# A change to a kernel

A Trainium2 kernel in raw Bass. Each change is traced through the code before it is run; then its result is given, and at the end why.

## The inputs

The reference program's inputs, by name, type and shape:

~~~text
L0_attn_x: float32 [16, 512, 128]
L0_attn_context: float32 [2, 256, 128]
L0_attn_Wqkvu: float32 [512, 128]
L0_attn_bqkvu: float32 [512]
L0_attn_Wout: float32 [128, 128]
L0_attn_bout: float32 [128]
L0_attn_theta: float32 [16, 1, 8]
L0_attn_ln_w: float32 [128]
L0_attn_ln_b: float32 [128]
L0_ffn_gate_weight: float32 [16, 128]
L0_ffn_We_gate: float32 [16, 128, 64]
L0_ffn_We_up: float32 [16, 128, 64]
L0_ffn_We_down: float32 [16, 64, 128]
L0_ffn_Ws_gate: float32 [128, 128]
L0_ffn_Ws_up: float32 [128, 128]
L0_ffn_Ws_down: float32 [128, 128]
L1_attn_ln_scale: float32 [128]
L1_attn_ln_bias: float32 [128]
L1_attn_wq: float32 [128, 128]
L1_attn_wk: float32 [128, 128]
L1_attn_wv: float32 [128, 128]
L1_ffn_w1: float32 [128, 512]
L1_ffn_b1: float32 [512]
L1_ffn_w2: float32 [512, 128]
L1_ffn_b2: float32 [128]
~~~

## The kernel

This version passes the check below. Parts that the changes do not touch are left out, as marked.

~~~python
from contextlib import ExitStack
import numpy as np
import concourse.bass as bass
from concourse import mybir
F32 = mybir.dt.float32
F32R = mybir.dt.float32r
ALU = mybir.AluOpType
ACT = mybir.ActivationFunctionType
AX = mybir.AxisListType
P = 128
NB = 16
N = 512
T = N // P
D = 128
H, DH = 16, 8
E = 16
I_E = 64
TE = E * I_E // P
NT = TE + 1
FT = 4
GRP = 4
HG = H // GRP
# ... lines 23 to 29 left out
    def __init__(self, sem, per, pre=0):
        self.sem, self.per, self.pre = sem, per, pre
    def at(self, i, n):
        return i * self.per + (self.pre + n)
class Chain:
    def __init__(self, eng, sem):
        self.eng, self.sem, self.n = eng, sem, 0
    def step(self, ins):
        ins.then_inc(self.sem, 1)
        self.n += 1
    def settle(self, but=0):
        self.eng.wait_ge(self.sem, self.n - but)
MAX_ROW = 3 * DH
ATT, MLP = "att", "mlp"
SIDE = [ATT, MLP, ATT, MLP]
SIDE_BATCH = [0, 1, 1, 0]
MAIN_BATCH = [1, 1, 0, 0]
NM = len(SIDE)
# ... lines 48 to 59 stand in the diff
            return ctx.enter_context(nc.sbuf_tensor(name, shape, dt))
        def ps(name, shape):
            return ctx.enter_context(nc.psum_tensor(name, shape, F32))
        def sig(name, per, pre=0):
            return Signal(ctx.enter_context(nc.semaphore(name)), per, pre)
# ... lines 65 to 88 left out
        hit = sb("hit", [P, T, E])
        first = sb("first", [P, T, E])
        second = sb("second", [P, T, E])
        rest = sb("rest", [P, T, E])
        share = sb("share", [P, T, E])
        m1 = sb("m1", [P, T, 1])
# ... lines 95 to 105 stand in the diff
        kc = sb("kc", [P, 2, T, D])
        qa = sb("qa", [P, T, P])
# ... lines 108 to 116 left out
        on = sb("on", [P, T, D])
        og = sb("og", [P, T, D])
# ... lines 119 to 126 stand in the diff
        x_loaded = [sig(f"x_loaded{p}", 16) for p in range(2)]
        stored = [sig(f"stored{p}", 16, 16) for p in range(2)]
        mv_ready = sig("mv_ready", NM, 1)
        rstd_ready = sig("rstd_ready", NM, 1)
        z_ready = sig("z_ready", NM, 1)
        zT_ready = sig("zT_ready", NM, 1)
# ... lines 133 to 136 left out
        lg_ready = sig("lg_ready", NM, 1)
        score_ready = sig("score_ready", NM, 1)
        comb_ready = sig("comb_ready", NM, 1)
        combT_ready = sig("combT_ready", NM, 1)
        cT_ready = sig("cT_ready", NM, 1)
        gate_ready = sig("gate_ready", NT * NM, NT)
# ... lines 143 to 149 stand in the diff
        side_done = sig("side_done", NM, 1)
        smv_ready = sig("smv_ready", NM)
        srstd_ready = sig("srstd_ready", NM)
        sz_ready = sig("sz_ready", NM)
        szT_ready = sig("szT_ready", NM)
        xhs_ready = sig("xhs_ready", NM)
        xls_ready = sig("xls_ready", NM)
        xb_ready = sig("xb_ready", NM)
# ... lines 158 to 172 left out
        mv2_ready = sig("mv2_ready", N_ATT)
        rstd2_ready = sig("rstd2_ready", N_ATT)
# ... lines 175 to 186 stand in the diff
        @block.sync
        def _(sp):
            for p in range(2):
                sp.dma_start(xin[p][:], xd[p]).then_inc(x_loaded[p].sem, 16)
            for p in range(2):
                sp.dma_start(xo[p][:, 0, :], ident_dram).then_inc(stored[p].sem, 16)
            def store(i, m):
                p = SIDE_BATCH[m]
                sp.wait_ge(side_done.sem, side_done.at(i, m + 1))
                sp.dma_start(md[i * 2 + (PAD - p)], xo[p][:]).then_inc(stored[p].sem, 16)
            def load(i, m, batch):
# ... lines 198 to 216 stand in the diff
                sp.wait_ge(x_loaded[p].sem, 16 * (turns + 1 - p))
                sp.wait_ge(stored[p].sem, 16 * (turns + 1 + p))
        @block.gpsimd
        def _(pool):
# ... lines 221 to 226 left out
            def scale_offset(scale, off, tmp, mean_var, ready, value, done):
# ... lines 228 to 234 left out
                nc.gpsimd.tensor_scalar(off[:], off[:], -1.0, None, ALU.mult).then_inc(done.sem, 1)
            def main_normalise(q, i):
                rsqrt(rstd[:, :, 0], vpe, mv, mv_ready, mv_ready.at(i, q + 1), rstd_ready)
                pool.wait_ge(rstd_ready.sem, rstd_ready.at(i, q + 1))
                own.step(nc.gpsimd.tensor_tensor(z[:], source(q)[:], mv[:, :, 0:1].broadcast_to([P, T, D]),
# ... lines 240 to 247 stand in the diff
            main_normalise(-1, 0)
# ... lines 249 to 256 stand in the diff
                        nc.gpsimd.tensor_tensor(kc[:, 1], kvu[:, :, 0:D], w["sin_t"][:],
                                                ALU.mult).then_inc(ks_ready.sem, 1)
                        pool.wait_ge(qa_ready.sem, qa_ready.at(i, a + 1))
                        own.step(nc.gpsimd.tensor_tensor(qc[:, 0], qa[:], w["cos_c"][:], ALU.mult))
                        nc.gpsimd.tensor_tensor(qc[:, 1], qa[:], w["sin_c"][:], ALU.mult).then_inc(qc_ready.sem, 1)
                        pool.wait_ge(kvu_out.sem, kvu_out.at(i, T * (a + 1)))
                        own.step(nc.gpsimd.tensor_tensor(uw[:], kvu[:, :, 2 * D:], w["lnw"][:], ALU.mult))
                        own.step(nc.gpsimd.tensor_tensor(ub[:], kvu[:, :, 2 * D:], w["lnb"][:], ALU.mult))
                        scale_offset(rstd2, off2, vpe2, mv2, mv2_ready, mv2_ready.at(i, a + 1), rstd2_ready)
                        pool.wait_ge(on_ready.sem, on_ready.at(i, a + 1))
# ... lines 267 to 273 stand in the diff
                act.wait_ge(zT_ready.sem, zT_ready.at(i, q + 1))
                nc.scalar.activation(xh[q % 2][:], Z[:], ACT.Copy).then_inc(xh_ready.sem, 1)
            def logits_half(q, i):
                act.wait_ge(logits_ready.sem, logits_ready.at(i, q + 1))
                nc.scalar.activation(lb[:], Z[:, :, E:2 * E], ACT.Copy).then_inc(lb_ready.sem, 1)
# ... lines 279 to 284 stand in the diff
                                               scale=scale[:, t:t + 1])
                return ins
# ... lines 287 to 292 left out
            def side_high(i, k):
                act.wait_ge(szT_ready.sem, szT_ready.at(i, k + 1))
                nc.scalar.activation(xhs[:], S[0][:], ACT.Copy).then_inc(xhs_ready.sem, 1)
            def hidden(m, k, i):
                act.wait_ge(hid_mm.sem, hid_mm.at(i, FT * nth(m) + k + 1))
                nc.scalar.activation(hs[k % 2][:], S[1][:], ACT.Relu,
                                     bias=w["b1"][:, k:k + 1]).then_inc(hid_ready.sem, 1)
            def slot(m, i, side, prepare):
# ... lines 301 to 317 stand in the diff
                        a = nth(m)
                        if n == 4:
                            act.wait_ge(kvu_out.sem, kvu_out.at(i, T * (a + 1)))
                            nc.scalar.activation(kvu[:, :, 0:D], kvu[:, :, 0:D], ACT.Silu).then_inc(ka_ready.sem, 1)
                            act.wait_ge(q_mm.sem, q_mm.at(i, a + 1))
                            nc.scalar.activation(qa[:], S[1][:], ACT.Silu, bias=w["bq"][:]).then_inc(qa_ready.sem, 1)
                        if n == 7:
                            out_normalise(a, i)
                    elif side == MLP:
# ... lines 327 to 341 stand in the diff
                    slot(m, i, SIDE[m], True)
            slot(0, turns, None, False)
            side_normalise(1, turns, 0)
            side_high(turns, 0)
            for k in range(FT):
                hidden(1, k, turns)
        @block.vector
        def _(dve):
            own = Chain(dve, dve_own)
            def step(ins):
                own.step(ins)
            def parts(src, st):
                for t in range(T):
                    ins = nc.vector.bn_stats(st[:, t], src[:, t])
                step(ins)
            def total(st, m, done):
                own.settle()
                nc.vector.memset(nudge[:], 0.0)
                for t in range(T):
                    ins = nc.vector.bn_aggr(m[:, t], st[:, t])
                ins.then_inc(done.sem, 1)
            def statistics(src, st, m, done):
                parts(src, st)
                total(st, m, done)
            def main_stats(q, i):
                if q % 2 == 1:
                    p = MAIN_BATCH[q]
                    dve.wait_ge(x_loaded[p].sem, x_loaded[p].at(i, 32 if q == 3 else 16))
                elif q == 0:
                    dve.wait_ge(main_done.sem, main_done.at(i, -1))
                else:
                    dve.wait_ge(side_done.sem, side_done.at(i, q - 1))
                statistics(source(q), stats, mv, mv_ready)
            def main_low(q, i):
                dve.wait_ge(xh_ready.sem, xh_ready.at(i, q + 1))
                nc.vector.tensor_tensor(xl[q % 2][:], Z[:], xh[q % 2][:], ALU.subtract).then_inc(xl_ready.sem, 1)
            def logits(q, i):
                dve.wait_ge(lb_ready.sem, lb_ready.at(i, q + 1))
                nc.vector.tensor_tensor(lg[:], Z[:, :, 0:E], lb[:], ALU.add).then_inc(lg_ready.sem, 1)
# ... lines 381 to 403 left out
            def routing_next(q, i):
# ... lines 405 to 418 left out
                step(nc.vector.tensor_tensor(share[:], sc[:], wide(den), ALU.mult))
            def routing_weights(q, i):
# ... lines 421 to 450 stand in the diff
                                               op0=ALU.mult, op1=ALU.add).then_inc(main_done.sem, 1)
            def side_parts(m, i):
                dve.wait_ge(main_done.sem, main_done.at(i, m))
                parts(xw[SIDE_BATCH[m]], stats_s)
            def side_low(i, k):
                dve.wait_ge(xhs_ready.sem, xhs_ready.at(i, k + 1))
                nc.vector.tensor_tensor(xls[:], S[0][:], xhs[:], ALU.subtract).then_inc(xls_ready.sem, 1)
            def mlp_residual(p, i):
                dve.wait_ge(stored[p].sem, stored[p].at(i, 0))
                nc.vector.scalar_tensor_tensor(out=xo[p][:], in0=S[0][:], scalar=0.5, in1=xb[:],
                                               op0=ALU.mult, op1=ALU.add).then_inc(side_done.sem, 1)
            def side_residual(m, i):
                p = SIDE_BATCH[m]
                dve.wait_ge(side_mm.sem, side_mm.at(i, m + 1))
                dve.wait_ge(xb_ready.sem, xb_ready.at(i, m + 1))
# ... lines 466 to 469 left out
            def last_residual():
                dve.wait_ge(side_mm.sem, side_mm.at(turns, 1))
                dve.wait_ge(xb_ready.sem, xb_ready.at(turns, 1))
# ... lines 473 to 478 left out
            def turn_keys(a, i):
                dve.wait_ge(ka_ready.sem, ka_ready.at(i, a + 1))
                nc.vector.tensor_tensor(kc[:, 0], kvu[:, :, 0:D], w["cos_t"][:], ALU.mult).then_inc(kc_ready.sem, 1)
            def mask_heads(a, i):
                dve.wait_ge(kv_mm.sem, kv_mm.at(i, a + 1))
                nc.vector.tensor_tensor(kvm[:], S[0][:, 0:2], w["heads"][:], ALU.mult).then_inc(kvm_ready.sem, 1)
# ... lines 485 to 487 left out
            def slot(m, i, side, before, prepare):
                a, steps = nth(m), PREPARE[side or MLP]
                if side:
                    side_parts(m, i)
                for n in range(NT):
# ... lines 493 to 495 left out
                    if n == 0:
                        if side:
                            total(stats_s, mv_s, smv_ready)
                        if before == MLP:
                            side_residual(NM - 1 if m == 0 else m - 1, i - 1 if m == 0 else i)
                    else:
# ... lines 502 to 507 stand in the diff
                        if n == 3:
                            kvu_bias(a, (0, 1), i)
# ... lines 510 to 512 left out
                        if n == 6:
                            out_stats(a, i)
# ... lines 515 to 522 stand in the diff
                            routing_scores(m + 1, i)
                        if n == steps["best"]:
                            routing_best(m + 1, i)
                        if n == steps["next"]:
# ... lines 527 to 535 stand in the diff
            slot(-1, 0, None, None, True)
            for i in range(turns):
                for m in range(NM):
                    slot(m, i, SIDE[m], SIDE[m - 1] if i + m > 0 else None, True)
            slot(0, turns, None, MLP, False)
            dve.wait_ge(main_done.sem, main_done.at(turns, 1))
            statistics(xw[SIDE_BATCH[1]], stats_s, mv_s, smv_ready)
            side_low(turns, 0)
            last_residual()
        @block.tensor
        def _(pe):
            def flat(t):
# ... lines 548 to 553 stand in the diff
            def logits(q, i):
                pe.wait_ge(xl_ready.sem, xl_ready.at(i, q + 1))
                for t in range(T):
                    pe.matmul(Z[:, t, 0:2 * E], xh[q % 2][:, t], w["router"][:], start=True, stop=False,
                              skip_group_check=True)
                    mm = pe.matmul(Z[:, t, 0:2 * E], xl[q % 2][:, t], w["router"][:], start=False, stop=True,
                                   skip_group_check=True)
                mm.then_inc(logits_ready.sem, 1)
            def product(bank, wh, wl, high, low):
                pe.matmul(flat(bank), wh, flat(high), start=True, stop=False)
                pe.matmul(flat(bank), wl, flat(high), start=False, stop=False)
                return pe.matmul(flat(bank), wh, flat(low), start=False, stop=True)
            def down(bank, hid, wd, first):
                for t in range(T):
                    mm = pe.matmul(bank[:, t], hid[:, t], wd, start=(first and t == 0), stop=True,
                                   skip_group_check=True)
                return mm
            def moe_down(m, n, i):
                if n == 0:
                    pe.wait_ge(main_done.sem, main_done.at(i, m))
                    pe.wait_ge(up_used.sem, up_used.at(i, NT * m + 1))
# ... lines 575 to 594 stand in the diff
                for t in range(T):
                    mm = pe.transpose(S[0][:, t], zs[:, t], w["ident"][:])
                mm.then_inc(szT_ready.sem, 1)
            def side_input(i, k):
                pe.wait_ge(xls_ready.sem, xls_ready.at(i, k + 1))
            def hidden(m, k, i):
                if k > 0:
                    pe.wait_ge(hid_ready.sem, hid_ready.at(i, FT * nth(m) + k))
                product(S[1], w["w1h"][:, k], w["w1l"][:, k], xhs, xls).then_inc(hid_mm.sem, 1)
            def mlp_down(m, k, i):
                pe.wait_ge(hid_ready.sem, hid_ready.at(i, FT * nth(m) + k + 1))
                mm = down(S[0], hs[k % 2], w["w2"][:, k], k == 0)
                if k == FT - 1:
                    mm.then_inc(side_mm.sem, 1)
# ... lines 609 to 617 left out
            def queries(a, i):
                pe.wait_ge(kvu_out.sem, kvu_out.at(i, T * a + 3))
                product(S[1], w["wqh"][:], w["wql"][:], xhs, xls).then_inc(q_mm.sem, 1)
            def keys_values(a, i):
                pe.wait_ge(kc_ready.sem, kc_ready.at(i, a + 1))
                pe.wait_ge(ks_ready.sem, ks_ready.at(i, a + 1))
                for c in range(2):
                    for t in range(T):
                        mm = pe.matmul(S[0][:, c], kc[:, c, t], kvu[:, t, D:2 * D], start=(t == 0),
                                       stop=(t == T - 1), skip_group_check=True)
                mm.then_inc(kv_mm.sem, 1)
            def attend(a, i):
                pe.wait_ge(qc_ready.sem, qc_ready.at(i, a + 1))
                pe.wait_ge(kvm_ready.sem, kvm_ready.at(i, a + 1))
                for t in range(T):
                    for c in range(2):
                        mm = pe.matmul(S[1][:, t], qc[:, c, t], kvm[:, c], start=(c == 0), stop=(c == 1),
                                       skip_group_check=True)
                mm.then_inc(o_mm.sem, 1)
            def out_transposes(a, i):
                pe.wait_ge(og_ready.sem, og_ready.at(i, a + 1))
                for t in range(T):
                    mm = pe.transpose(S[0][:, t], og[:, t], w["ident"][:])
                mm.then_inc(oT_mm.sem, 1)
            def slot(m, i, side, prepare):
                g0, a, steps = NT * m, nth(m), PREPARE[side or MLP]
                high, low = xh[m % 2], xl[m % 2]
                pe.wait_ge(xl_ready.sem, xl_ready.at(i, m + 1))
                for n in range(NT):
# ... lines 647 to 666 stand in the diff
                        if n == 3:
                            kvu_product(m, (0, 1), i)
# ... lines 669 to 677 left out
                    if prepare and n == steps["transpose"]:
                        main_transposes(m + 1, i)
                    if prepare and n == steps["logits"]:
# ... lines 681 to 686 stand in the diff
                        if n == 5:
                            keys_values(a, i)
# ... lines 689 to 694 stand in the diff
                    slot(m, i, SIDE[m], True)
            slot(0, turns, None, False)
            side_transposes(turns, 0)
            side_input(turns, 0)
# ... lines 699 to 723 left out
def build_back(nc, weights, mid_dram, out_dram, staged_dram, tail_dram, batches):
    w = weights
    with ExitStack() as ctx:
        def sb(name, shape, dt=F32):
            return ctx.enter_context(nc.sbuf_tensor("b_" + name, shape, dt))
        def ps(name, shape=(P, T, P)):
            return ctx.enter_context(nc.psum_tensor("b_" + name, list(shape), F32))
        def sig(name, per):
            return Signal(ctx.enter_context(nc.semaphore("b_" + name)), per)
# ... lines 733 to 761 left out
        PV = ps("PV")
# ... lines 763 to 781 left out
        preset = ctx.enter_context(nc.semaphore("b_preset"))
# ... lines 783 to 788 left out
        dve_own = ctx.enter_context(nc.semaphore("b_dve_own"))
        pool_own = ctx.enter_context(nc.semaphore("b_pool_own"))
        md = mid_dram.rearrange("b (p t) d -> b p t d", p=P)
        od = out_dram.rearrange("b (p t) d -> b p t d", p=P)
        class Batch:
# ... lines 794 to 803 left out
            def number(self):
                return self.turn * 2 + self.off
            def at(self, signal, n):
                return self.turn * (2 * signal.per) + (self.off * signal.per + n)
# ... lines 808 to 822 left out
        def _(sp):
# ... lines 824 to 826 left out
            def stage_batch(B):
                if not B.exists:
                    return
                sp.wait_ge(khi_ready.sem, B.at(khi_ready, 1))
# ... lines 831 to 833 left out
                sp.wait_ge(klo_ready.sem, B.at(klo_ready, 1))
                stage(B, 0, klo, 2)
                sp.wait_ge(qhi_ready.sem, B.at(qhi_ready, 1))
                stage(B, 1, qhi, 0)
                stage(B, 1, qhi, 2)
                sp.wait_ge(qlo_ready.sem, B.at(qlo_ready, 1))
                stage(B, 1, qlo, 1)
                if B.first:
                    sp.wait_ge(preset, 64)
            def free_strips(B, g):
                if not B.first:
                    sp.wait_ge(made["st"].sem, B.at(made["st"], HG * T * (g + 1) - UNITS))
# ... lines 846 to 854 left out
            def shift(C, g):
                if not C.exists:
                    return
                sp.wait_ge(used["nm"].sem, C.at(used["nm"], g + 1))
# ... lines 859 to 861 left out
            def batch_steps(B):
                nxt, prv, ahead = B + 1, B + -1, B + 2
                if ahead.exists:
                    if B.exists:
                        sp.wait_ge(xx_ready.sem, B.at(xx_ready, 1))
                    p = ahead.parity
                    sp.dma_start(x[p][:], md[ahead.number + PAD]).then_inc(loaded[p].sem, 16)
# ... lines 869 to 872 left out
                if nxt.exists:
                    sp.wait_ge(staged.sem, nxt.at(staged, 16 * 6))
# ... lines 875 to 879 left out
                if prv.exists:
                    p = prv.parity
                    sp.wait_ge(used["y"].sem, prv.at(used["y"], 2))
                    sp.dma_start(od[prv.number], res[p][:]).then_inc(stored[p].sem, 16)
            for p in range(2):
                for which in range(2):
                    sp.dma_start(staged_dram[p, which][:, MAX_ROW:, :], tail_dram[which]).then_inc(preset, 16)
            program(batch_steps)
            for p in range(2):
                sp.wait_ge(stored[p].sem, 16 * (batches // 2))
        @block.gpsimd
        def _(pool):
# ... lines 892 to 906 left out
            def low_part(lo, whole, hi, name, done, C):
                pool.wait_ge(used[name].sem, C.at(used[name], 1))
                nc.gpsimd.tensor_tensor(lo[:], whole[:], hi[:], ALU.subtract).then_inc(done.sem, 1)
# ... lines 910 to 1011 left out
        def _(dve):
# ... lines 1013 to 1017 left out
            def total(k):
# ... lines 1019 to 1021 left out
                for t in range(T):
                    ins = nc.vector.bn_aggr(mv[:, t], st[:, t])
                ins.then_inc(mv_ready[k].sem, 1)
            def small(B, rel, name, n):
# ... lines 1026 to 1030 left out
                if name == "xt":
                    dve.wait_ge(xh_ready.sem, C.at(xh_ready, 1))
                    nc.vector.tensor_tensor(xl[:], m[:], xh[:], ALU.subtract).then_inc(used["xt"].sem, 1)
                elif name == "ot":
# ... lines 1035 to 1042 left out
                    nc.vector.tensor_tensor(
                        osum[:, :, n * HG * DH:(n + 1) * HG * DH].rearrange("p t (j e) -> p t j e", j=HG),
                        o[:, :, :, 0:DH], rden[:].broadcast_to([P, T, HG, DH]), ALU.mult).then_inc(used["ot"].sem, 1)
                elif name == "y":
# ... lines 1047 to 1051 left out
                    nc.vector.scalar_tensor_tensor(out=res[p][:, half], in0=m[:, 0:2], scalar=0.5, in1=xfb[:, half],
                                                   op0=ALU.mult, op1=ALU.add).then_inc(used["y"].sem, 1)
            def side(B, k):
# ... lines 1055 to 1111 left out
        def _(pe):
            def flat(t):
                return t[:].rearrange("p a b -> p (a b)")
            def product(bank, wh, wl, a, b):
                pe.matmul(flat(bank), wh, flat(a), start=True, stop=False)
                pe.matmul(flat(bank), wl, flat(a), start=False, stop=False)
                return pe.matmul(flat(bank), wh, flat(b), start=False, stop=True)
# ... lines 1119 to 1130 left out
            def small(B, rel, name, n):
# ... lines 1132 to 1139 left out
                if name in ("kp", "qp"):
                    pe.wait_ge(used["xt"].sem, C.at(used["xt"], 1))
                    r = "wk" if name == "kp" else "wq1"
                    mm = product(m, w[r + "h"][:], w[r + "l"][:], xh, xl)
                elif name == "xt":
                    pe.wait_ge(xn_ready.sem, C.at(xn_ready, 1))
                    for t in range(T):
                        mm = pe.transpose(m[:, t], xn[:, t], w["ident"][:])
                elif name == "ft":
                    pe.wait_ge(zf_ready.sem, C.at(zf_ready, 1))
                    for t in range(T):
                        mm = pe.transpose(m[:, t], zf[:, t], w["ident"][:])
                elif name == "v":
                    pe.wait_ge(used["xt"].sem, C.at(used["xt"], 1))
                    for t in range(T):
                        pe.matmul(m[:, t], xh[:, t], w["wvh"][:], start=True, stop=False, skip_group_check=True)
                        pe.matmul(m[:, t], xh[:, t], w["wvl"][:], start=False, stop=False, skip_group_check=True)
                        mm = pe.matmul(m[:, t], xl[:, t], w["wvh"][:], start=False, stop=True,
                                       skip_group_check=True)
                elif name == "nm":
                    pe.wait_ge(used["mx"].sem, C.at(used["mx"], (n + 1) * HG * T))
                    mm = pe.transpose(m[0:32, 0], nm[n % 2][:], w["ident"][:])
                elif name == "ot":
                    pe.wait_ge(pv_out.sem, C.at(pv_out, n + 1))
                    for t in range(T):
                        mm = pe.transpose(m[:, t], oTs[n % 2][:, t], w["ident"][:])
                elif name == "y":
                    pe.wait_ge(used["g"].sem, C.at(used["g"], FT))
                    for t in range(2):
                        for f in range(FT):
                            mm = pe.matmul(m[:, t], hid[f][:, 2 * n + t], w["w2"][:, f], start=(f == 0),
                                           stop=(f == FT - 1), skip_group_check=True)
                else:
                    pe.wait_ge(fl_ready.sem, C.at(fl_ready, 1))
                    mm = product(m, w["w1h"][:, n], w["w1l"][:, n], fh, fl)
                mm.then_inc(made[name].sem, 1)
            def scores(B, k, j):
# ... lines 1177 to 1196 left out
            def weighted(B, k):
# ... lines 1198 to 1206 left out
                for j in range(HG):
                    mm = pe.matmul(flat(PV)[rows_of(j)], va[B.parity][:, kt, g * HG + j], pr[k % 2][:, j],
                                   start=(kt == 0), stop=(kt == T - 1), skip_group_check=True)
                mm.then_inc(pv_mm.sem, 1)
# ... lines 1211 to 1225 left out
def build_weights(nc, front, back, a):
    w, wanted = {}, {}
    def sb(name, shape, dt=F32):
        wanted[name] = (shape, dt)
# ... lines 1230 to 1250 left out
    parts = {
        "router": (None, None),
        "wg": [P, NT, P], "wu": [P, NT, P], "wq": [P, P], "wkvu": [P, 3 * D], "w1": [P, FT, P],
# ... lines 1254 to 1260 stand in the diff
            sb(name + "l", shape, F32R)
    for name in ("cos_t", "sin_t", "cos_c", "sin_c"):
        sb(name, [P, T, P])
    for scope, keep in ((back, True), (front, False)):
        for name, (shape, dt) in wanted.items():
            if (name in BACK_WEIGHTS) == keep:
                w[name] = scope.enter_context(nc.sbuf_tensor("w_" + name, shape, dt))
    with ExitStack() as tmp:
        def scratch(name, shape, dt=F32):
# ... lines 1270 to 1276 stand in the diff
        angle = {f: scratch("angle_" + f, [P, T, P]) for f in ("sin", "cos")}
        turned = {f: tmp.enter_context(nc.psum_tensor("t_turned_" + f, [P, T, P], F32)) for f in angle}
        def sem(name):
            return tmp.enter_context(nc.semaphore("w_" + name))
        group = {
            "tables": [(theta_t[:], a["theta_t"]), (pos_t[:], a["c_pos_t"]), (w["ident"][:], plain["ident"][1])],
# ... lines 1283 to 1290 stand in the diff
            "down": [(w["wd"][:, 0], a["Ws_down"]),
                     (w["wd"][:, 1:], a["We_down"].rearrange("(n e) i h -> (e i) n h", e=2))],
            "plain": [(w[n][:], src) for n, (_, src) in plain.items() if n != "ident"],
# ... lines 1294 to 1299 left out
        def load(eng, g):
            for dst, src in group[g]:
                eng.dma_start(dst, src).then_inc(loaded[g], 16)
        def wait_loads(eng, g):
            eng.wait_ge(loaded[g], 16 * len(group[g]))
# ... lines 1305 to 1308 left out
        def low_parts(eng, ops, which):
            for k in which:
                whole, high, low = halves[k]
                eng.wait_ge(high_ready, k + 1)
                ops.tensor_tensor(low, whole, high, ALU.subtract)
        @block.sync
        def _(sp):
            for g in ("tables", "others", "plain"):
                load(sp, g)
            for g in ("down", "plain"):
                wait_loads(sp, g)
# ... lines 1320 to 1327 left out
        def _(dve):
# ... lines 1329 to 1332 left out
            for f, quarter in (("sin", 0.0), ("cos", 0.25)):
# ... lines 1334 to 1342 left out
                for part in TWO_PI:
                    own.settle()
                    own.step(nc.vector.scalar_tensor_tensor(out=r[:], in0=turns_[:], scalar=-part, in1=src[:],
                                                            op0=ALU.mult, op1=ALU.add))
                    src = r
                own.settle()
                own.step(nc.vector.tensor_scalar(r[:], r[:], float(quarter * 2 * np.pi), PI_32,
                                                 ALU.add, ALU.min))
# ... lines 1351 to 1357 stand in the diff
        @block.scalar
        def _(act):
            load(act, "moe")
            load(act, "down")
            wait_loads(act, "moe")
            for k, (whole, high, _) in enumerate(halves):
                if k == first_others:
                    wait_loads(act, "others")
                nc.scalar.activation(high, whole, ACT.Copy).then_inc(high_ready, 1)
# ... lines 1367 to 1373 left out
        def _(pe):
            wait_loads(pe, "tables")
            for n, f in enumerate(angle):
                pe.wait_ge(table_ready, n + 1)
                for t in range(T):
                    mm = pe.transpose(turned[f][:, t], w[f + "_t"][:, t], w["ident"][:])
                mm.then_inc(turned_ready, 1)
    return w
def lay_out(inputs):
# ... lines 1383 to 1395 left out
    return {
# ... lines 1397 to 1405 left out
        "b1": np.asarray(inputs["L1_ffn_b1"]).reshape(FT, P).T, "b2": rows(inputs["L1_ffn_b2"]),
        "lns": rows(inputs["L1_attn_ln_scale"]), "lnsb": rows(inputs["L1_attn_ln_bias"]),
        "wv": inputs["L1_attn_wv"],
        "wq1": inputs["L1_attn_wq"], "wk": inputs["L1_attn_wk"],
        "theta_t": rows(theta), "c_pos_t": np.broadcast_to(pos[:, :, None], (P, T, P)),
# ... lines 1411 to 1418 stand in the diff
    import concourse.bacc as bacc
    from concourse.bass_utils import run_bass_kernel_spmd
    nc = bacc.Bacc("TRN2", target_bir_lowering=False, num_devices=1)
    arrays, args = {}, {}
    for name, a in lay_out(inputs).items():
        a = np.ascontiguousarray(a)
        arrays[f"in_{name}"] = a
        args[name] = nc.dram_tensor(f"in_{name}", a.shape, mybir.dt.from_np(a.dtype), kind="ExternalInput").ap()
# ... lines 1427 to 1438 stand in the diff
~~~

## The check

Each version is built for the chip and then run in the instruction-level simulator with its race detector on. The run must end, and the outputs must be finite and agree with the reference within bounds. A version can fail by a data race, a semaphore race, a deadlock, NaN or inf, wrong values, a read of memory that it has not written, or a refusal by the build. The simulator fills memory that was never written with NaN and refuses most reads of bytes that still belong to an earlier tile.

## Change 1, to the kernel above

~~~diff
--- before.py
+++ after.py
@@ -48,12 +48,12 @@
 N_ATT, N_MLP = SIDE.count(ATT), SIDE.count(MLP)
 PAD = 2
 PREPARE = {
-    MLP: {"statistics": 2, "transpose": 4, "low": 4, "logits": 5, "scores": 6, "best": 6, "next": 7, "weights": 8},
-    ATT: {"statistics": 1, "transpose": 3, "low": 3, "logits": 4, "scores": 5, "best": 6, "next": 7, "weights": 8},
+    MLP: {"statistics": 1, "transpose": 3, "low": 3, "logits": 4, "scores": 6, "best": 6, "next": 7, "weights": 7},
+    ATT: {"statistics": None, "transpose": 2, "low": 2, "logits": 3, "scores": 5, "best": 6, "next": 7, "weights": 7},
 }
 def nth(m):
     return SIDE[:m].count(SIDE[m])
-def build_front(nc, weights, x_dram, mid_dram, ident_dram, turns):
+def build_front(nc, weights, x_dram, mid_dram, ident_dram, spread_dram, turns):
     w = weights
     with ExitStack() as ctx:
         def sb(name, shape, dt=F32):
@@ -95,11 +95,10 @@
         m2 = sb("m2", [P, T, 1])
         r1 = sb("r1", [P, T, 1])
         den = sb("den", [P, T, 1])
-        comb = sb("comb", [P, T, E])
-        comb2 = sb("comb2", [P, T, P])
-        combh = sb("combh", [P, T, E], F32R)
-        cT = [sb(f"cT{p}", [P, T, P], F32R) for p in range(2)]
-        sbuf_s = [sb(f"s{p}", [P, T, P]) for p in range(2)]
+        comb = sb("comb", [P, T, P])
+        cT = [sb(f"cT{p}", [E, T, P]) for p in range(2)]
+        cw = [sb(f"cw{p}", [P, TE, T, P]) for p in range(2)]
+        sbuf_s = [sb(f"s{p}", [P, T, P]) for p in range(3)]
         su = [sb(f"su{k}", [P, T, P]) for k in range(2)]
         h = [sb(f"h{k}", [P, T, P]) for k in range(3)]
         kvu = sb("kvu", [P, T, 3 * D])
@@ -119,8 +118,7 @@
         oT = sb("oT", [P, T, P])
         hs = [sb(f"hs{k}", [P, T, P]) for k in range(2)]
         G = [ps(f"G{k}", [P, T, P]) for k in range(2)]
-        U = ps("U", [P, T, P])
-        C = ps("C", [P, T, P])
+        U = [ps(f"U{k}", [P, T, P]) for k in range(2)]
         Y = ps("Y", [P, T, P])
         Z = ps("Z", [P, T, P])
         S = [ps(f"S{k}", [P, T, P]) for k in range(2)]
@@ -143,7 +141,6 @@
         act_done = sig("act_done", NT * NM, NT)
         up_ready = sig("up_ready", NT * NM, NT)
         up_used = sig("up_used", NT * NM, NT)
-        weight_ready = sig("weight_ready", TE * NM, TE)
         h_ready = sig("h_ready", TE * NM, TE)
         down_done = sig("down_done", NT * NM, NT)
         main_done = sig("main_done", NM, 2)
@@ -175,12 +172,20 @@
         og_ready = sig("og_ready", N_ATT)
         oT_mm = sig("oT_mm", N_ATT)
         oT_ready = sig("oT_ready", N_ATT)
+        spread = [ctx.enter_context(nc.semaphore(f"spread{n}")) for n in range(TE)]
+        rows_out = ctx.enter_context(nc.semaphore("rows_out"))
         comb_cleared = ctx.enter_context(nc.semaphore("comb_cleared"))
         dve_own = ctx.enter_context(nc.semaphore("dve_own"))
         pool_own = ctx.enter_context(nc.semaphore("pool_own"))
         xd = x_dram.rearrange("b (p t) d -> b p t d", p=P)
         md = mid_dram.rearrange("b (p t) d -> b p t d", p=P)
         block = ctx.enter_context(nc.Block())
+        slots = NM * turns + 2
+        def number(m, i):
+            return NM * i + m + 1
+        def wait_for(eng, signal, i, n):
+            if signal.at(i, n) > 0:
+                eng.wait_ge(signal.sem, signal.at(i, n))
         def source(q):
             b = MAIN_BATCH[q % NM]
             return xin[b] if q % 2 == 1 else xw[b]
@@ -198,19 +203,32 @@
                 p = MAIN_BATCH[m]
                 sp.wait_ge(main_done.sem, main_done.at(i, m + 1))
                 sp.dma_start(xin[p][:], xd[batch]).then_inc(x_loaded[p].sem, 16)
+            def spread_weights(q, i):
+                k = number(q, i)
+                p = k % 2
+                sp.wait_ge(cT_ready.sem, cT_ready.at(i, q + 1))
+                if k >= 2:
+                    for n in range(TE):
+                        sp.wait_ge(spread[n], 32 * (k - 1))
+                sp.dma_start(spread_dram[p], cT[p][:].rearrange("e t p -> e (t p)")).then_inc(rows_out, 16)
+                if k >= 2:
+                    sp.wait_ge(h_ready.sem, TE * (k - 1))
+                sp.wait_ge(rows_out, 16 * (k + 1))
+                for n in range(TE):
+                    for e in range(2):
+                        sp.dma_start(cw[p][e * I_E:(e + 1) * I_E, n].rearrange("p t q -> p (t q)"),
+                                     spread_dram[p][2 * n + e:2 * n + e + 1].broadcast_to([I_E, N])
+                                     ).then_inc(spread[n], 16)
+            spread_weights(-1, 0)
+            spread_weights(0, 0)
             load(0, -1, 2)
-            if turns > 2:
-                for i in range(turns - 2):
-                    store(i, 1)
-                    load(i, 1, i * 2 + 3)
-                    store(i, 3)
-                    load(i, 3, i * 2 + 4)
-            store(turns - 2, 1)
-            load(turns - 2, 1, 2 * turns - 1)
-            store(turns - 2, 3)
-            load(turns - 2, 3, 2 * turns - 2)
-            store(turns - 1, 1)
-            store(turns - 1, 3)
+            for i in range(turns):
+                for m in range(NM):
+                    spread_weights(m + 1, i)
+                    if m % 2 == 1:
+                        store(i, m)
+                        if i < turns - 1:
+                            load(i, m, min(i * 2 + 3 + m // 2, 2 * turns - 1 - m // 2))
             sp.wait_ge(side_done.sem, side_done.at(turns, 1))
             sp.dma_start(md[2 * turns - 1 + PAD], xo[1][:]).then_inc(stored[1].sem, 16)
             for p in range(2):
@@ -240,8 +258,9 @@
                                                  ALU.subtract))
                 own.settle()
                 nc.gpsimd.tensor_tensor(z[:], z[:], rstd[:].broadcast_to([P, T, D]), ALU.mult).then_inc(z_ready.sem, 1)
-            def side_start(m, i, k):
+            def side_start(i, k):
                 scale_offset(rstd_s, off_s, vpe_s, mv_s, smv_ready, smv_ready.at(i, k + 1), srstd_ready)
+            def side_bias(m, i, k):
                 pool.wait_ge(side_done.sem, side_done.at(i, k))
                 bias = w["bout"] if SIDE[m] == ATT else w["b2h"]
                 nc.gpsimd.tensor_tensor(xb[:], xw[SIDE_BATCH[m]][:], bias[:], ALU.add).then_inc(xb_ready.sem, 1)
@@ -249,8 +268,13 @@
             main_normalise(0, 0)
             for i in range(turns):
                 for m in range(NM):
-                    side_start(m, i, m)
-                    main_normalise(m + 1, i)
+                    if SIDE[m] == ATT:
+                        main_normalise(m + 1, i)
+                        side_start(i, m)
+                    else:
+                        side_start(i, m)
+                        main_normalise(m + 1, i)
+                    side_bias(m, i, m)
                     if SIDE[m] == ATT:
                         a = nth(m)
                         pool.wait_ge(ka_ready.sem, ka_ready.at(i, a + 1))
@@ -267,7 +291,8 @@
                         own.step(nc.gpsimd.tensor_tensor(og[:], on[:], uw[:], ALU.mult))
                         own.settle()
                         nc.gpsimd.tensor_tensor(og[:], og[:], ub[:], ALU.add).then_inc(og_ready.sem, 1)
-            side_start(1, turns, 0)
+            side_start(turns, 0)
+            side_bias(1, turns, 0)
         @block.scalar
         def _(act):
             def main_high(q, i):
@@ -279,6 +304,12 @@
             def scores(q, i):
                 act.wait_ge(lg_ready.sem, lg_ready.at(i, q + 1))
                 nc.scalar.activation(en[:], lg[:], ACT.Exp, scale=-1.0).then_inc(score_ready.sem, 1)
+            def weight_rows(q, i):
+                k = number(q, i)
+                act.wait_ge(combT_ready.sem, combT_ready.at(i, q + 1))
+                if k >= 2:
+                    act.wait_ge(rows_out, 16 * (k - 1))
+                nc.scalar.activation(cT[k % 2][:], Z[0:E], ACT.Copy).then_inc(cT_ready.sem, 1)
             def normalise(out, src, scale, off):
                 for t in range(T):
                     ins = nc.scalar.activation(out[:, t], src[:, t], ACT.Identity, bias=off[:, t:t + 1],
@@ -301,17 +332,15 @@
                 g0, steps = NT * m, PREPARE[side or MLP]
                 for n in range(NT):
                     act.wait_ge(gate_ready.sem, gate_ready.at(i, g0 + n + 1))
-                    if n >= 2:
-                        act.wait_ge(up_used.sem, up_used.at(i, g0 + n - 1))
-                    nc.scalar.activation(sbuf_s[n % 2][:], G[n % 2][:], ACT.Silu).then_inc(act_done.sem, 1)
-                    if n == 0:
-                        act.wait_ge(combT_ready.sem, combT_ready.at(i, m + 1))
-                        nc.scalar.activation(cT[m % 2][:], Z[:], ACT.Copy).then_inc(cT_ready.sem, 1)
+                    wait_for(act, up_used, i, g0 + n - 2)
+                    nc.scalar.activation(sbuf_s[n % 3][:], G[n % 2][:], ACT.Silu).then_inc(act_done.sem, 1)
                     if n == 0 and side == MLP:
                         act.wait_ge(oT_mm.sem, oT_mm.at(i, nth(m - 1) + 1))
                         nc.scalar.activation(oT[:], S[0][:], ACT.Copy).then_inc(oT_ready.sem, 1)
                     if n == 1 and side:
                         side_normalise(m, i, m)
+                    if prepare and n == steps["transpose"]:
+                        main_high(m + 1, i)
                     if n == 2 and side:
                         side_high(i, m)
                     if side == ATT:
@@ -327,15 +356,16 @@
                         if 3 <= n < 3 + FT:
                             hidden(m, n - 3, i)
                     if prepare:
-                        if n == steps["transpose"]:
-                            main_high(m + 1, i)
                         if n == steps["logits"]:
                             logits_half(m + 1, i)
                         if n == steps["logits"] + 1:
                             scores(m + 1, i)
+                        if n == steps["weights"] + 1:
+                            weight_rows(m + 1, i)
             main_high(-1, 0)
             logits_half(-1, 0)
             scores(-1, 0)
+            weight_rows(-1, 0)
             slot(-1, 0, None, True)
             for i in range(turns):
                 for m in range(NM):
@@ -421,30 +451,24 @@
                 own.settle(1)
                 step(nc.vector.tensor_tensor(first[:], first[:], second[:], ALU.add))
                 own.settle()
-                step(nc.vector.tensor_tensor(comb[:], first[:], share[:], ALU.mult))
-                own.settle()
-                step(nc.vector.tensor_copy(combh[:], comb[:]))
-                own.settle()
-                step(nc.vector.tensor_copy(comb2[:, :, 0:E], combh[:]))
-                nc.vector.tensor_tensor(comb2[:, :, E:2 * E], comb[:], combh[:],
-                                        ALU.subtract).then_inc(comb_ready.sem, 1)
+                wait_for(dve, combT_ready, i, q)
+                nc.vector.tensor_tensor(comb[:, :, 0:E], first[:], share[:], ALU.mult).then_inc(comb_ready.sem, 1)
             def activated(m, n, i):
-                g0, c0 = NT * m, TE * m
+                g0 = NT * m
+                s, out = sbuf_s[n % 3], h[0] if n == 0 else su[n % 2]
+                if n > 0:
+                    wait_for(dve, h_ready, i, TE * m + max(n - 2, 0))
                 dve.wait_ge(act_done.sem, act_done.at(i, g0 + n + 1))
                 dve.wait_ge(up_ready.sem, up_ready.at(i, g0 + n + 1))
-                if n >= 3:
-                    dve.wait_ge(h_ready.sem, h_ready.at(i, c0 + n - 2))
-                elif c0 + n > 2:
-                    dve.wait_ge(h_ready.sem, h_ready.at(i, c0))
-                out = h[0] if n == 0 else su[n % 2]
-                nc.vector.tensor_tensor(out[:], U[:], sbuf_s[n % 2][:], ALU.mult).then_inc(up_used.sem, 1)
+                ins = nc.vector.tensor_tensor(out[:], U[n % 2][:], s[:], ALU.mult)
+                ins.then_inc(up_used.sem, 1)
             def routed(m, n, i):
-                g0, c0 = NT * m, TE * m
+                g0, k = NT * m, number(m, i)
                 dve.wait_ge(up_used.sem, up_used.at(i, g0 + n + 1))
-                dve.wait_ge(weight_ready.sem, weight_ready.at(i, c0 + n))
+                dve.wait_ge(spread[n - 1], 32 * (k + 1))
                 if n >= 3:
                     dve.wait_ge(down_done.sem, down_done.at(i, g0 + n - 2))
-                nc.vector.tensor_tensor(h[n % 3][:], C[:], su[n % 2][:], ALU.mult).then_inc(h_ready.sem, 1)
+                nc.vector.tensor_tensor(h[n % 3][:], su[n % 2][:], cw[k % 2][:, n - 1], ALU.mult).then_inc(h_ready.sem, 1)
             def main_residual(m, i):
                 dve.wait_ge(down_done.sem, down_done.at(i, NT * (m + 1)))
                 nc.vector.scalar_tensor_tensor(out=xw[MAIN_BATCH[m]][:], in0=Y[:], scalar=0.5, in1=source(m)[:],
@@ -502,6 +526,8 @@
                         routed(m, n, i)
                     if n == 1 and before == ATT:
                         side_residual(m - 1, i)
+                    if prepare and n == steps["low"]:
+                        main_low(m + 1, i)
                     if n == 2 and side:
                         side_low(i, m)
                     if side == ATT:
@@ -515,8 +541,6 @@
                     if prepare:
                         if n == steps["statistics"]:
                             main_stats(m + 1, i)
-                        if n == steps["low"]:
-                            main_low(m + 1, i)
                         if n == steps["logits"]:
                             logits(m + 1, i)
                         if n == steps["scores"]:
@@ -527,9 +551,11 @@
                             routing_next(m + 1, i)
                         if n == steps["weights"]:
                             routing_weights(m + 1, i)
+                if prepare and side != ATT and not (m == NM - 1 and i == turns - 1):
+                    main_stats((m + 2) % NM, i + (m + 2) // NM)
                 main_residual(m, i)
             nc.vector.memset(xw[1][:], 0.0).then_inc(main_done.sem, 1)
-            nc.vector.memset(comb2[:, :, 2 * E:], 0.0).then_inc(comb_cleared, 1)
+            nc.vector.memset(comb[:, :, E:], 0.0).then_inc(comb_cleared, 1)
             nc.vector.memset(nudge[:], 0.0).then_inc(side_done.sem, 1)
             for f in (main_stats, main_low, logits, routing_scores, routing_best, routing_next, routing_weights):
                 f(-1, 0)
@@ -548,6 +574,7 @@
                 return t[:].rearrange("p a b -> p (a b)")
             def main_transposes(q, i):
                 pe.wait_ge(z_ready.sem, z_ready.at(i, q + 1))
+                wait_for(pe, cT_ready, i, q)
                 for t in range(T):
                     mm = pe.transpose(Z[:, t], z[:, t], w["ident"][:])
                 mm.then_inc(zT_ready.sem, 1)
@@ -575,20 +602,13 @@
                 else:
                     pe.wait_ge(h_ready.sem, h_ready.at(i, TE * m + n))
                 down(Y, h[n % 3], w["wd"][:, n], n == 0).then_inc(down_done.sem, 1)
-            def comb_transposes(m, i):
-                if m < 0:
+            def comb_transposes(q, i):
+                if number(q, i) == 0:
                     pe.wait_ge(comb_cleared, 1)
-                pe.wait_ge(comb_ready.sem, comb_ready.at(i, m + 1))
+                pe.wait_ge(comb_ready.sem, comb_ready.at(i, q + 1))
                 for t in range(T):
-                    mm = pe.transpose(Z[:, t], comb2[:, t], w["ident"][:])
+                    mm = pe.transpose(Z[:, t], comb[:, t], w["ident"][:])
                 mm.then_inc(combT_ready.sem, 1)
-            def routing_weights(m, n, i):
-                if n == 1:
-                    pe.wait_ge(cT_ready.sem, cT_ready.at(i, m + 1))
-                else:
-                    pe.wait_ge(h_ready.sem, h_ready.at(i, TE * m + n - 1))
-                pe.matmul(flat(C), w["pairs"][:, n - 1], flat(cT[m % 2]), start=True,
-                          stop=True).then_inc(weight_ready.sem, 1)
             def side_transposes(i, k):
                 pe.wait_ge(side_done.sem, side_done.at(i, k))
                 pe.wait_ge(sz_ready.sem, sz_ready.at(i, k + 1))
@@ -647,20 +667,16 @@
                     if n >= 2:
                         pe.wait_ge(act_done.sem, act_done.at(i, g0 + n - 1))
                     product(G[n % 2], w["wgh"][:, n], w["wgl"][:, n], high, low).then_inc(gate_ready.sem, 1)
-                    if n >= 1:
-                        pe.wait_ge(up_used.sem, up_used.at(i, g0 + n))
-                    product(U, w["wuh"][:, n], w["wul"][:, n], high, low).then_inc(up_ready.sem, 1)
-                    if n == 0:
-                        comb_transposes(m, i)
-                        if side == MLP:
-                            out_transposes(nth(m - 1), i)
-                    else:
-                        routing_weights(m, n, i)
+                    if n >= 2:
+                        pe.wait_ge(up_used.sem, up_used.at(i, g0 + n - 1))
+                    product(U[n % 2], w["wuh"][:, n], w["wul"][:, n], high, low).then_inc(up_ready.sem, 1)
+                    if prepare and n == steps["weights"] + 1:
+                        comb_transposes(m + 1, i)
+                    if n == 0 and side == MLP:
+                        out_transposes(nth(m - 1), i)
                     if n == 1 and side == MLP:
                         pe.wait_ge(oT_ready.sem, oT_ready.at(i, nth(m - 1) + 1))
                         down(S[1], oT, w["wout"][:], True).then_inc(side_mm.sem, 1)
-                    if n == 2 and side:
-                        side_transposes(i, m)
                     if n == 3 and side:
                         side_input(i, m)
                     if side == ATT:
@@ -681,6 +697,8 @@
                         logits(m + 1, i)
                     if n >= 1:
                         moe_down(m, n - 1, i)
+                    if n == 2 and side:
+                        side_transposes(i, m)
                     if side == ATT:
                         if n == 4:
                             queries(a, i)
@@ -689,6 +707,7 @@
                 moe_down(m, NT - 1, i)
             main_transposes(-1, 0)
             logits(-1, 0)
+            comb_transposes(-1, 0)
             slot(-1, 0, None, True)
             for i in range(turns):
                 for m in range(NM):
@@ -1254,7 +1273,6 @@
         "wq1": [P, D], "wk": [P, D], "wv": [P, D],
     }
     sb("router", [P, 2 * E], F32R)
-    sb("pairs", [P, TE, P], F32R)
     for name, shape in parts.items():
         if name != "router":
             sb(name + "h", shape, F32R)
@@ -1270,7 +1288,6 @@
             return tmp.enter_context(nc.sbuf_tensor("t_" + name, shape, dt))
         raw = {name: scratch(name, shape) for name, shape in parts.items() if name != "router"}
         router = scratch("router", [P, E])
-        pairs = scratch("pairs", [P, TE, P])
         theta_t = scratch("theta_t", [P, T, P])
         pos_t = scratch("pos_t", [P, T, P])
         turns_ = scratch("turns", [P, T, P])
@@ -1283,8 +1300,7 @@
             "moe": [(router[:], a["gate_t"]),
                     (raw["wg"][:, 0], a["Ws_gate"]), (raw["wg"][:, 1:], a["we_gate_t"]),
                     (raw["wu"][:, 0], a["Ws_up"]), (raw["wu"][:, 1:], a["we_up_t"])],
-            "others": [(pairs[:], a["c_pairs"]),
-                       (raw["wq"][:], a["wqkvu_t"][:, 0:D]), (raw["wkvu"][:], a["wqkvu_t"][:, D:]),
+            "others": [(raw["wq"][:], a["wqkvu_t"][:, 0:D]), (raw["wkvu"][:], a["wqkvu_t"][:, D:]),
                        (raw["w1"][:], a["w1"].rearrange("h (n w) -> h n w", n=FT)),
                        (raw["wq1"][:], a["wq1"]), (raw["wk"][:], a["wk"]),
                        (raw["wv"][:], a["wv"])],
@@ -1351,7 +1367,6 @@
                 own.settle()
                 nc.vector.tensor_scalar(r[:], r[:], -PI_32, None, ALU.max).then_inc(angle_ready, 1)
             wait_loads(dve, "others")
-            nc.vector.tensor_copy(w["pairs"][:], pairs[:])
             low_parts(dve, nc.vector, range(first_dve, len(halves)))
             wait_loads(dve, "plain")
             nc.vector.tensor_scalar(w["b2h"][:], w["b2h"][:], 0.5, None, ALU.mult)
@@ -1411,8 +1426,6 @@
         "c_ident": np.eye(P, dtype=f),
         "c_ramp": np.broadcast_to(np.arange(E, 0, -1, dtype=f), (P, T, E)),
         "c_heads": np.broadcast_to((head[:, None] == head[None, :]).astype(f)[:, None], (P, 2, D)),
-        "c_pairs": ((np.arange(P)[:, None, None] < 2 * E) & (np.arange(P)[:, None, None] % E == 2 * np.arange(TE)[None, :, None]
-                    + (np.arange(P) // I_E)[None, None, :])).astype(f),
         "c_tail": tail,
     }
 def kernel(**inputs):
@@ -1427,12 +1440,13 @@
     shape = arrays["in_x"].shape
     assert shape == (NB, N, D)
     mid = nc.dram_tensor("mid", (PAD + NB, N, D), F32, kind="Internal").ap()
+    spread = nc.dram_tensor("spread", (2, E, N), F32, kind="Internal").ap()
     staging = nc.dram_tensor("staging", (2, 2, H, 32, N), F32, kind="Internal").ap()
     out = nc.dram_tensor("out", shape, F32, kind="ExternalOutput").ap()
     with ExitStack() as back:
         with ExitStack() as front:
             w = build_weights(nc, front, back, args)
-            build_front(nc, w, args["x"], mid, args["c_ident"], NB // 2)
+            build_front(nc, w, args["x"], mid, args["c_ident"], spread, NB // 2)
         build_back(nc, w, mid, out, staging, args["c_tail"], NB)
     r = run_bass_kernel_spmd(nc, [arrays], core_ids=[0])
     return r.results[0]["out"]
~~~

### Trace

1. Hunks in order.
 - `PREPARE` steps move earlier, and ATT `statistics` becomes None.
 - SBUF: `comb` widens to [P,T,P]; `comb2` and `combh` go; `cT` becomes [E,T,P]; `cw` x2 and a third `sbuf_s` arrive.
 - PSUM: `U` becomes two banks and `C` goes.
 - Semaphores: `weight_ready` goes; `spread[0..7]` and `rows_out` arrive, with `number` and `wait_for`.
 - SP gains `spread_weights`, and its store/load loop is folded.
 - Pool: `side_start` splits into `side_start` and `side_bias`, and for ATT `main_normalise` goes first.
 - ACT gains `weight_rows`; `main_high` moves.
 - DVE: `comb` is written directly; `activated`/`routed` change waits; `main_low` moves; a `main_stats` is added at slot end.
 - PE: `comb_transposes` runs one slot ahead, the pairs matmul goes, `side_transposes` moves after `moe_down`.
 - `pairs` and `c_pairs` go; DRAM `spread` (2,E,N) arrives.

2. Space. PSUM is G 2, U 2, Y, Z, S 2 = 8 banks of 2 KiB, exactly full. SBUF gains 2 x 16384 for `cw` plus 2048 for the third `s`, less `pairs` 4096 and small tiles. The full total rests on omitted lines, so no sum is formed. Operands: `Z[0:E]` read by ACT into a 32-bit `cT` is legal, and DMA touches only DRAM and SBUF.

3. Counts. `number(-1,0)`=0, `number(0,0)`=1, and the last is 4*turns+1. `cT_ready.at(i,q+1)` = 4i+q+2 = k+1, which matches. SP order is k=0,1, then `spread_weights(m+1,i)` gives 2,3,4,5, and the next turn starts at 6. Each slot finds its spread. Loads: x_loaded[0] gets 1+1+(turns-1), x_loaded[1] gets 1+(turns-1), as the final waits ask.

4. Does Z survive? `comb_transposes(q)` follows `comb_ready`, which follows DVE `logits` (after `lb_ready`), so both Z readers are done. The next `main_transposes` carries `wait_for(pe, cT_ready, i, q)`, so the ACT copy has finished. `comb[:, :, E:]` is cleared by memset with `comb_cleared`, waited at number 0; `comb` reuse waits `combT_ready`.

5. Deadlock around n=8? DVE issues `routing_weights` at n=7. PE at n=8 needs act_done and up_used only to g0+7, then transposes; ACT `weight_rows` follows activation 8; SP then spreads for the next slot. In slot -1, k=0 needs only the startup `weight_rows(-1,0)`. No cycle appears.

6. MoE buffers. `sbuf_s[n % 3]`: ACT waits up_used g0+n-2, exactly the use three earlier. `U[n % 2]` at n>=2 waits g0+n-1; at n=0,1 the previous slot's last `moe_down` waited `h_ready`, behind `activated(8)` on DVE. `su[n%2]` waits `h_ready` n-2, or the slot's base count for n<=2. `cw[p]` is rewritten after `h_ready` TE*(k-1), that is, slot k-2 fully read.

7. Can another increment meet a `spread[n]` wait? For n<=6, DVE waits 32*(k+1) before `routing_weights` at n=7, hence before the k+1 spread starts. For `spread[7]`, `routed(m,8)` comes after it. SP for k+1 waits only 32*k on `spread[7]`, which does not count k's two DMAs. The Trainium skill's DMA page says two DMAs in flight sharing a semaphore can satisfy a wait early, and that completion is not FIFO per issuing engine. This stays a doubt about a semaphore race.

8. Early `main_stats`. Slot -1 does q=0 at n=1 and q=1 at its end; slot 1 does q=2 and q=3; slot 3 does q=4 and then (1, i+1). The last turn is excluded. `mv` is overwritten after `main_low` of the previous q, which needed z_ready from Pool, so its reader is done. The x_loaded waits of 16 and 32 are supplied before the slot ends that need them.

9. Pool reordering: who reads `xw`, and who overwrites it? `side_bias` reads `xw[SIDE_BATCH[m]]`; `main_residual` writes `xw[MAIN_BATCH[m]]`. With SIDE_BATCH = [0,1,1,0] and MAIN_BATCH = [1,1,0,0], m=1 gives buffer 1 for both, and m=3 gives buffer 0 for both. So in slot 1 Pool reads xw[1] for `xb`, and DVE at the slot's end writes xw[1].
 Before the change, the `xb` add was issued ahead of `main_normalise(m+1)`. Its z_ready led to PE transposes, ACT `main_high` and DVE `main_low(m+1)`, all before `main_residual(m)`, with the read ahead of it in Pool's order.

10. What orders it now? In slot 1 Pool runs `side_start(i,1)`, `main_normalise(2,i)`, then `side_bias(1,i,1)`. The z_ready increment precedes the `xw[1]` read and proves nothing about it. Other candidates:
 - `main_residual` waits only `down_done.at(i, NT*(m+1))`, from PE.
 - PE in slot 1 waits on gate/up/h traffic, main_done, side_done, side input (sz, xls), og_ready, oT_ready, hid_ready, z_ready(2), cT_ready, xl_ready and comb_ready. None follows `xb`.
 - The slot-end `main_stats(3,i)` waits x_loaded[0] only.
 - `xb_ready` is the read's own signal; its DVE wait is in `side_residual(1)`, called at n==0 of slot 2, after `main_residual(1)` in DVE order.
 - The next Pool signal, rstd_ready/z_ready for q=3, is consumed in slot 2.
 `side_bias` does wait side_done for side 0, given at n==1 of slot 1, which bounds only its start. No printed line closes the gap. The skill's overview calls engines parallel, synchronised only through semaphores. The write-after-read on xw[1] is unordered, and recurs on xw[0] in slot 3.

11. Same question for m=0 and m=2: side buffers 0 and 1 against main buffers 1 and 0, disjoint within the slot. The slot 1 `main_residual` on xw[1] does not touch m=0's read of xw[0]. Only the MLP slots collide.

12. `side_start` without the side_done wait: `rstd_s` was last read by ACT `side_normalise` of the previous side, which preceded DVE `side_low`, which preceded `smv_ready`. That closes. In ATT slots `main_normalise(m+1)` finds `mv_ready` already given at the prior slot's end, so it cannot stall `side_start`.

13. Weighing. The `xw` read in `side_bias` against `main_residual` lacks any ordering path on every MLP side slot, so a race detector working from semaphore order should report it even where timing is kind. The `spread[7]` wait could be reported sooner as a semaphore race, but depends on how DMA increments from one queue are judged. Values would probably be right under simulated timing. The forecast is a data race on `xw[1]` in slot 1.

Verdict before the run: it fails with a data race (chance of passing: 12 in 100).

### Result

The version failed with a data race.

~~~text
RaceCondition: Single-core race (core 0)
WRITE(xw1) without proper synchronization with prior op READ(xw1) which is Pool instruction #53, but this WRITE is only synchronized with Pool instructions through #52.
Prior Instruction I-1278 :  PL TensorTensor wait:S[side_done]>=2 out=[dt.float32@xb_set:[[512, 128], [1, 512]]] in=[dt.float32@xw1_set:[[512, 128], [1, 512]], dt.float32@w_b2h_set:[[512, 128], [1, 512]]] op=AluOpType.add  update:S[xb_ready]++1
Current Instruction I-4370 : DVE TensorScalarPtr wait:S[down_done]>=27 out=[dt.float32@xw1_set:[[512, 128], [1, 512]]] in=[dt.float32@Y_set:[[512, 128], [1, 512]], 0.5, dt.float32@xin1_set:[[512, 128], [1, 512]]] op0=AluOpType.mult reverse0=False op1=AluOpType.add reverse1=False apply_transpose=False is_tensor_scalar_addr=False is_scalar_tensor_tensor=True is_tensor_tensor_scan=False negate_second_output=False  update:S[main_done]++1
~~~

## Trying a fix

Steps 9 and 10 found it: Pool #53 reads xw1 and raises xb_ready; DVE I-4370 writes xw1 knowing Pool only through #52. The DVE must wait for xb_ready before main_residual in MLP slots. For step 7's doubt about `spread[7]`, SP is also made to wait for all earlier spreads.

~~~diff
--- before.py
+++ after.py
@@ -208,7 +208,7 @@
                 p = k % 2
                 sp.wait_ge(cT_ready.sem, cT_ready.at(i, q + 1))
-                if k >= 2:
+                if k >= 1:
                     for n in range(TE):
-                        sp.wait_ge(spread[n], 32 * (k - 1))
+                        sp.wait_ge(spread[n], 32 * k)
                 sp.dma_start(spread_dram[p], cT[p][:].rearrange("e t p -> e (t p)")).then_inc(rows_out, 16)
                 if k >= 2:
@@ -554,4 +554,6 @@
                 if prepare and side != ATT and not (m == NM - 1 and i == turns - 1):
                     main_stats((m + 2) % NM, i + (m + 2) // NM)
+                if side == MLP:
+                    dve.wait_ge(xb_ready.sem, xb_ready.at(i, m + 1))
                 main_residual(m, i)
             nc.vector.memset(xw[1][:], 0.0).then_inc(main_done.sem, 1)
~~~

The xb_ready count 4i+m+1 is raised by the slot's own side_bias. That needs side_done and mv_ready, both given by DVE at n=1, so the new wait closes no cycle and covers both buffers. The SP wait names only DMAs already issued and puts each spread increment after the counted ones. No memory or semaphore is added. The main risk is a later race that the first stop hid, perhaps in left-out lines. Chance of passing: 84 in 100.

The patched version passed the check.

The run confirms that the patched version passes in the simulator; it was not run on a chip. The `xb_ready` hunk cures the reported race and keeps the early `main_normalise`. "The DVE must wait for xb_ready" is too strong: in MLP slots `side_bias` ahead of `main_normalise` would also do. The SP hunk was not tested alone. For `spread[0]` to `spread[6]` it adds no order, since `routed` has waited for the same counts before `routing_weights`, which leads to `cT_ready`.

## Why change 1 failed

The deciding rule is that a write must be ordered after every earlier read of the same bytes by another engine, by a wait or by a chain of waits. The Trainium skill's overview calls unsynchronised access between engines a real hazard. Before the change, `side_start` issued the add ahead of `main_normalise`, so the path from `z_ready` to `main_low(m + 1)` covered it. On a chip a late Pool add could read the new `xw[1]` and give a wrong residual; how often is not run.

The trace in hindsight. The forecast was right. Steps 9 and 10 decided it: they found the shared `xw[1]`, the moved `z_ready` increment and the late `xb_ready` wait.

No semaphore race was reported before the stop at slot 1, and the patched version changed the SP wait together with the other hunk.

The recurrence on `xw[0]` in slot 3 follows from the code but was not reported, since the run stopped at slot 1.

To carry over. When a reader is moved behind the increment that other engines wait on, redo the path from that reader to the next writer of the same buffer, in each slot where the two index tables pick one buffer. A wait on the reader's own signal helps only if the write is ordered after that wait, in the writer's own order or through a chain of waits.
